# A change to a kernel

A Trainium2 kernel in raw Bass. Each change is traced through the code before it is run; then its result is given, and at the end why.

## The inputs

From the reference program:

~~~python
kernel_name = 'mk_flamingo_gated_d1_seqx_r8_4a287d'
~~~

The reference program's inputs, by name, type and shape:

~~~text
x: float32 [8, 128, 256]
ctx_2048: float32 [8, 128, 256]
g_xattn: float32 [1]
g_ffn: float32 [1]
L0_xattn_ssm_kernel: float32 [16, 256]
L0_xattn_D: float32 [16]
L0_ffn_gating_w: float32 [256, 8]
L0_ffn_w1: float32 [8, 256, 1024]
L0_ffn_b1: float32 [8, 1024]
L0_ffn_w2: float32 [8, 1024, 256]
L0_ffn_b2: float32 [8, 256]
~~~

## The kernel

This version passes the check below. Parts that the changes do not touch are left out, as marked.

~~~python
from contextlib import ExitStack
import concourse.bass as bass
from concourse import mybir
F32 = mybir.dt.float32
F32R = mybir.dt.float32r
F16 = mybir.dt.float16
BF16 = mybir.dt.bfloat16
I32 = mybir.dt.int32
U32 = mybir.dt.uint32
ALU = mybir.AluOpType
ACT = mybir.ActivationFunctionType
AX_X = mybir.AxisListType.X
P = 128
HEAD_DIM = 8
TOP_K = 2
LN_EPS = 1e-5
NORM_EPS = 1e-8
OUT_OF_BOUNDS = 8192.0
def wait_for(engine, semaphore, value):
    if not isinstance(value, int) or value > 0:
        engine.wait_ge(semaphore, value)
def build_gated_block(nc, x, ctx, g_xattn, g_ffn, ssm_kernel, D_skip, gating_w, w1, b1, w2, b2, out):
    B, S, DM = x.shape
    H, L = ssm_kernel.shape
    E, _, HID = w1.shape
    HALVES = DM // P
    T = B * S
    CAP = -(-T * TOP_K * 5 // (E * 4))
    SLOTS = E * CAP
    TILES = SLOTS // P
    PAIRS = E // 2
    TPP = TILES // PAIRS
    CH = HID // P
    KVW = B * HEAD_DIM * HEAD_DIM
    HEAD_RING = 4
    KV_RING = 2
    SKEW = 2
    PROD_RING = 4
    HEAD_LOOPS = H // HEAD_RING
    GB = B // 2
    ENDS = 4
    EB = B // ENDS
    assert S == P and H * HEAD_DIM == P and L == DM and HALVES == 2 and KVW == 512
    assert 2 * CAP == TPP * P and TPP == 5 and CH == 8
    ROW = P + L
    skewed = nc.dram_tensor("skewed_kernels", (H, P * (ROW + 1)), F32, kind="Internal").ap()
    tokens_dram = nc.dram_tensor("tokens_dram", (T, DM), F32, kind="Internal").ap()
    picks_dram = nc.dram_tensor("picks_dram", (TOP_K * T, DM), F32, kind="Internal").ap()
    with ExitStack() as stack:
        def sb(name, shape, dt=F32):
            return stack.enter_context(nc.sbuf_tensor(name, shape, dt))
        def ps(name, shape, dt=F32):
            return stack.enter_context(nc.psum_tensor(name, shape, dt))
        def sem(name):
            return stack.enter_context(nc.semaphore(name))
        x_sb = sb("x_sb", [P, B, DM])
        ctx_sb = sb("ctx_sb", [P, B, DM])
        xn_sb = sb("xn_sb", [P, B, DM])
        ctxT = sb("ctxT", [P, HALVES, B, P])
        qT = sb("qT", [P, HALVES, B, P])
        attnT = sb("attnT", [P, HALVES, B, P])
# ... lines 62 to 64 left out
        kv_space = sb("kv_space", [P, KV_RING * HALVES * KVW])
        kv = [kv_space[:, i * HALVES * KVW:(i + 1) * HALVES * KVW].rearrange("p (k c) -> p k c", k=HALVES)
              for i in range(KV_RING)]
        prod = [sb(f"prod{i}", [P, KVW]) for i in range(PROD_RING)]
        xnT = [kv_space[:, i * GB * S:(i + 1) * GB * S] for i in range(HALVES)]
        logitsT = sb("logitsT", [E, GB * S])
        ident = sb("ident", [P, P])
        gate_sb = sb("gate_sb", [P, HALVES, E])
        bias_rows = sb("bias_rows", [E * (CH + HALVES), P])
        biasT = sb("biasT", [P, E * (CH + HALVES)])
        gates2 = sb("gates2", [P, 2])
        tanh2 = sb("tanh2", [P, 2])
        stats = sb("stats", [P, B, 6])
        moments = sb("moments", [P, B, 2])
        rstd = sb("rstd", [P, B])
        minus_half = sb("minus_half", [P, B])
        neg_mean = sb("neg_mean", [P, B])
        shift = sb("shift", [P, GB])
        NR = TOP_K * B
        POOL_HOTS = 4
        expert_iota = sb("expert_iota", [P, E])
# ... lines 86 to 88 left out
        before = sb("before", [P, P], BF16)
        ones = sb("ones", [P, P], BF16)
        logits = sb("logits", [P, B, E])
        small = sb("small", [P, 4, B])
# ... lines 93 to 108 left out
        tile_ids = sb("tile_ids", [P, NR, TILES], F16)
        col_hot = sb("col_hot", [P, NR, P], F16)
# ... lines 111 to 119 left out
        in_hi = [sb(f"in_hi{a}", [P, HALVES, CAP], F32R) for a in range(2)]
        in_lo = [sb(f"in_lo{a}", [P, HALVES, CAP], F32R) for a in range(2)]
        hid = [sb(f"hid{i}", [P, CAP]) for i in range(2)]
        HR = 4
        hid_hi = [sb(f"hid_hi{i}", [P, CAP], F32R) for i in range(HR)]
        hid_lo = [sb(f"hid_lo{i}", [P, CAP], F32R) for i in range(HR)]
        outT = qT[:].rearrange("p k b c -> p (k b c)")[:, 0:HALVES * 2 * CAP].rearrange("p (k s) -> p k s", k=HALVES)
# ... lines 127 to 129 left out
        bank = [ps(f"bank{i}", [P, 512]) for i in range(8)]
        conv_bank = bank[0:4]
        turn_bank = bank[4:6]
        misc_bank = bank[6]
        pos_bank = bank[7]
        up_bank = bank[0:2]
        down_bank = [bank[2:4], bank[4:6]]
        back_bank = bank[6]
# ... lines 138 to 140 left out
        x_loaded = [sem(f"x_loaded{q}") for q in range(2)]
# ... lines 142 to 146 left out
        consts_made = sem("consts_made")
        dve_step = sem("dve_step")
        pool_step = sem("pool_step")
        act_step = sem("act_step")
        turned = sem("turned")
        turn_out = sem("turn_out")
        variance_ready = sem("variance_ready")
        rstd_ready = sem("rstd_ready")
        shift_ready = sem("shift_ready")
        q_ready = sem("q_ready")
        kv_ready = sem("kv_ready")
        kv_used = sem("kv_used")
        conv_ready = sem("conv_ready")
        conv_used = sem("conv_used")
        multiplied = sem("multiplied")
        summed = sem("summed")
        back_turned = sem("back_turned")
        x2_ready = sem("x2_ready")
        xn_ready = [sem(f"xn_ready{q}") for q in range(2)]
        xn_stored = sem("xn_stored")
        xn_turned = sem("xn_turned")
        xnT_ready = sem("xnT_ready")
        gated = sem("gated")
        logitsT_ready = sem("logitsT_ready")
        logits_turned = sem("logits_turned")
        tanh_ready = sem("tanh_ready")
        shifted = sem("shifted")
        exp_ready = sem("exp_ready")
# ... lines 175 to 206 left out
        def row_bank(t, alone):
            return turn_in if alone and t % 2 else back_bank
        INPUTS_AT = (2, 6)
        SPLITS_AT = 2
        PIECES = 4
        PW = HALVES * HID // PIECES
        def w1_block(t, k, c):
            return t[:, k * HID + c * P:k * HID + (c + 1) * P]
        def w2_block(t, c, m):
            return t[:, c * DM + m * P:c * DM + (m + 1) * P]
# ... lines 217 to 228 left out
            def skew(n):
                heads = slice(SKEW * n, SKEW * (n + 1))
                dst = bass.AP(skewed.tensor, SKEW * n * P * (ROW + 1),
                              [[P * (ROW + 1), SKEW], [ROW + 1, P], [1, ROW]])
                sp.dma_start(dst, kern_sb[heads, :].unsqueeze(1).broadcast_to([SKEW, P, ROW])
                             ).then_inc(kern_in_dram[n], 16)
            def load_toeplitz(j, ring):
                for i in range(HEAD_RING):
                    if not ring and i % SKEW == 0:
                        sp.wait_ge(kern_in_dram[i // SKEW], 16)
                    if ring:
                        sp.wait_ge(kv_used, HEAD_RING * (j - 1) + i + 1)
                    src = skewed[bass.ds(HEAD_RING * j + i, 1), 0:P * ROW].rearrange("a (m l) -> (a m) l", m=P)
                    sp.dma_start(toep[i][:], src[:, P:P + L]).then_inc(toep_loaded[i], 16)
# ... lines 243 to 254 left out
            def load_weights(g, a):
                n = 2 * g + a
                sp.dma_start(w_raw[a][0][:].rearrange("p (k h) -> p k h", k=HALVES),
                             w1[bass.ds(n, 1)].rearrange("e (k p) h -> p (e k) h", p=P)
                             ).then_inc(w_loaded[a][0], 16)
                sp.dma_start(w_raw[a][1][:].rearrange("p (c d) -> p c d", c=CH),
                             w2[bass.ds(n, 1)].rearrange("e (c p) d -> p (e c) d", p=P)
                             ).then_inc(w_loaded[a][1], 16)
# ... lines 263 to 295 left out
        def _(pool):
            nc.gpsimd.memset(ident[:], 0.0).then_inc(pool_step, 1)
            nc.gpsimd.memset(ones[:], 1.0).then_inc(pool_step, 1)
            pool.wait_ge(pool_step, 2)
            nc.gpsimd.affine_select(out=ident[:], in_=ident[:], pattern=[[-1, P]], compare_op=ALU.not_equal,
                                    fill=1.0, base=0, channel_multiplier=1).then_inc(consts_made, 1)
            nc.gpsimd.affine_select(out=before[:], in_=ones[:], pattern=[[1, P]], compare_op=ALU.is_gt,
                                    fill=0.0, base=0, channel_multiplier=-1).then_inc(consts_made, 1)
            nc.gpsimd.iota(expert_iota[:], [[1, E]], base=0, channel_multiplier=0,
                           allow_small_or_imprecise_dtypes=True).then_inc(consts_made, 1)
            nc.gpsimd.iota(tile_iota[:], [[1, TILES]], base=0, channel_multiplier=0,
                           allow_small_or_imprecise_dtypes=True).then_inc(consts_made, 1)
            nc.gpsimd.iota(col_iota[:], [[1, P]], base=0, channel_multiplier=0,
                           allow_small_or_imprecise_dtypes=True).then_inc(consts_made, 1)
            nc.gpsimd.iota(item_id[:], [[S, B], [T, TOP_K]], base=1, channel_multiplier=1,
                           allow_small_or_imprecise_dtypes=True).then_inc(consts_made, 1)
            nc.gpsimd.memset(minus_half[:], -0.5).then_inc(pool_step, 1)
            nc.gpsimd.memset(zeros[:], 0.0).then_inc(zeroed, 1)
            def make_kv(j, first):
                for i in range(HEAD_RING):
                    h = HEAD_RING * j + i
                    if not first or i >= KV_RING:
                        pool.wait_ge(kv_used, h - KV_RING + 1)
                    for half in range(HALVES):
                        c = ctxT[:, half, :, bass.ds(HEAD_DIM * h, HEAD_DIM)]
                        shape = [P, B, HEAD_DIM, HEAD_DIM]
                        nc.gpsimd.tensor_tensor(
                            kv[i % KV_RING][:, half, :].rearrange("p (b j i) -> p b j i", b=B, j=HEAD_DIM),
                            c.unsqueeze(3).broadcast_to(shape), c.unsqueeze(2).broadcast_to(shape),
                            ALU.mult).then_inc(kv_ready, 1)
            def inverse_deviation(count):
                pool.wait_ge(variance_ready, count)
                group = slice(GB * ((count - 1) % 2), GB * ((count - 1) % 2 + 1))
                nc.gpsimd.tensor_tensor(rstd[:, group], rstd[:, group], minus_half[:, group], ALU.pow
                                        ).then_inc(rstd_ready, 1)
# ... lines 331 to 337 left out
            def w2_piece(n, a, q):
                pool.wait_ge(w_hi_ready, 2 * PIECES * n + PIECES + q + 1)
                cols = slice(q * PW, (q + 1) * PW)
                nc.gpsimd.tensor_tensor(w_lo[a][1][:, cols], w_raw[a][1][:, cols],
                                        w_hi[a][1][:, cols].bitcast(F32), ALU.subtract).then_inc(w2_lo_ready, 1)
            last_token = nc.gpsimd.to_reg(T - 1)
            last_pick = nc.gpsimd.to_reg(TOP_K * T - 1)
            def gather(g, tiles):
                for t in tiles:
                    nc.gpsimd.indirect_dma_start(
                        gathered[:, t, :], None, tokens_dram,
                        bass.IndirectOffsetOnAxis(ap=source_row[:, TPP * g + t:TPP * g + t + 1], axis=0),
                        bounds_check=last_token, oob_is_err=False).then_inc(gather_a if t < 3 else gather_b, 16)
            def scatter(g, t):
                pool.wait_ge(row_ready, TPP * g + t + 1)
                nc.gpsimd.indirect_dma_start(
                    picks_dram, bass.IndirectOffsetOnAxis(ap=target_row[:, TPP * g + t:TPP * g + t + 1], axis=0),
                    rows[:, t, :], None,
                    bounds_check=last_pick, oob_is_err=False).then_inc(scattered, 16)
            for q in range(PIECES):
                w2_piece(0, 0, q)
            inverse_deviation(3)
            pool.wait_ge(rstd_ready, 3)
            nc.gpsimd.tensor_tensor(shift[:], neg_mean[:, 0:GB], rstd[:, 0:GB], ALU.mult).then_inc(shift_ready, 1)
            inverse_deviation(4)
            pool.wait_ge(slot_col_ready, 1)
            for r in range(NR - POOL_HOTS, NR):
                nc.gpsimd.tensor_scalar(col_hot[:, r, :], col_iota[:], slot_col[:, r // TOP_K, r % TOP_K:r % TOP_K + 1], None,
                                        ALU.is_equal).then_inc(pool_hots, 1)
            pool.wait_ge(xn_stored, 16 * 2)
            pool.wait_ge(rows_known, 2)
            gather(0, range(TPP))
            pool.wait_ge(picks_zeroed, 16 * TOP_K)
            for g in range(PAIRS):
                for q in range(PIECES):
# ... lines 373 to 375 left out
                if g < PAIRS - 1:
                    pool.wait_ge(in_turned, HALVES * (2 * g + 2))
                    gather(g + 1, range(TPP))
                for q in range(PIECES):
# ... lines 380 to 386 left out
        def _(pe):
            def turn(use, src, half, b0):
                wait_for(pe, turn_out, use - 1)
                for q in range(4):
                    b = b0 + q
                    last = pe.transpose(turn_bank[use % 2][:, q * P:(q + 1) * P],
                                        src[:, b, half * P:(half + 1) * P], ident[:])
                last.then_inc(turned, 1)
            pe.wait_ge(consts_made, 1)
            use = 0
            for b0 in (0, GB):
                pe.wait_ge(ctx_loaded[b0 // GB], 16)
                for half in range(HALVES):
                    turn(use, ctx_sb, half, b0)
                    use += 1
            for b0 in (0, GB):
                pe.wait_ge(q_ready, b0 + GB)
                for half in range(HALVES):
                    turn(use, xn_sb, half, b0)
                    use += 1
            pe.wait_ge(consts_loaded, 16 * 5)
            NB = E * (CH + HALVES)
            pe.transpose(misc_bank[:, 0:NB], bias_rows[:], ident[0:NB, 0:NB]).then_inc(turned, 1)
            def convolve(j, first):
                for i in range(HEAD_RING):
                    h = HEAD_RING * j + i
                    pe.wait_ge(toep_loaded[i], 16 * (j + 1))
                    pe.wait_ge(kv_ready, HALVES * (h + 1))
                    y0, y1 = conv_bank[2 * (i % 2)], conv_bank[2 * (i % 2) + 1]
                    k = kv[i % KV_RING]
                    if not first or i >= 2:
                        pe.wait_ge(conv_used, HALVES * (h - 1))
                    pe.matmul(y0[:], toep[i][:, 0:P], k[:, 0, :], start=True, stop=True).then_inc(conv_ready, 1)
                    pe.matmul(y1[:], toep[i][:, P:L], k[:, 0, :], start=True, stop=False)
                    pe.matmul(y1[:], toep[i][:, 0:P], k[:, 1, :], start=False, stop=True).then_inc(kv_used, 1)
            convolve(0, True)
            with pe.Fori(1, HEAD_LOOPS) as j:
                convolve(j, False)
            pe.wait_ge(summed, HALVES * H)
            for b in range(B):
                for half in range(HALVES):
                    last = pe.transpose(conv_bank[b // 2][:, (b % 2) * DM + half * P:(b % 2) * DM + (half + 1) * P],
                                        attnT[:, half, b, :], ident[:])
                last.then_inc(back_turned, 1)
            pe.wait_ge(turn_out, 8)
            for q in range(2):
                pe.wait_ge(xn_ready[q], GB)
                for half in range(HALVES):
                    if q == 1:
                        pe.wait_ge(xnT_ready, half + 1)
                    for b in range(GB):
                        last = pe.transpose(turn_bank[half][:, b * S:(b + 1) * S],
                                            xn_sb[:, q * GB + b, half * P:(half + 1) * P], ident[:])
                    last.then_inc(xn_turned, 1)
                for half in range(HALVES):
                    pe.wait_ge(xnT_ready, HALVES * q + half + 1)
                    last = pe.matmul(pos_bank[0:E, :], gate_sb[:, half, :], xnT[half],
                                     start=(half == 0), stop=(half == HALVES - 1))
                last.then_inc(gated, 1)
                pe.wait_ge(logitsT_ready, q + 1)
                for b in range(GB):
                    col = 256 + (q * GB + b) * E
                    last = pe.transpose(misc_bank[:, col:col + E], logitsT[:, b * S:(b + 1) * S], ident[0:E, 0:E])
            last.then_inc(logits_turned, 1)
            pe.wait_ge(taken_ready, 1)
            flat = taken[:].rearrange("p b e -> p (b e)")
            for b in range(B - 1):
# ... lines 454 to 459 left out
            for r in range(NR):
                if r < NR - POOL_HOTS:
                    pe.wait_ge(dve_hots, r + 1)
                else:
                    pe.wait_ge(pool_hots, r - (NR - POOL_HOTS) + 1)
                last = pe.matmul(misc_bank[:, 128:128 + TILES], col_hot[:, r, :], tile_ids[:, r, :],
                                 start=(r == 0), stop=(r == NR - 1))
            last.then_inc(table_ready, 1)
            def inputs(g, a, half):
                if half == 0:
                    pe.wait_ge(gather_a, 16 * 3 * (g + 1))
                    if a == 1:
                        pe.wait_ge(gather_b, 16 * 2 * (g + 1))
                wait_for(pe, in_lo_ready, HALVES * (2 * g + a))
                if half == 1:
                    wait_for(pe, row_ready, TPP * g - 3)
                if a == 0:
                    pieces = [(0, 0, P, 0), (1, 0, P, P), (2, 0, P // 2, 2 * P)]
                else:
                    pieces = [(3, 0, P, P // 2), (4, 0, P, P // 2 + P), (2, P // 2, P, 0)]
                for t, p0, p1, col in pieces:
                    last = pe.transpose(in_bank[half][:, col:col + p1 - p0],
                                        gathered[p0:p1, t, half * P:(half + 1) * P], ident[p0:p1, p0:p1])
                last.then_inc(in_turned, 1)
# ... lines 484 to 509 left out
            def back(g, t, alone=False):
                if t == 0:
                    pe.wait_ge(outT_ready, 2 * g + 1)
                if t == 2:
                    pe.wait_ge(outT_ready, 2 * g + 2)
                if t == 2 and not alone:
                    pe.wait_ge(in_lo_ready, HALVES * (2 * g + 4))
                wait_for(pe, row_ready, TPP * g + t - (1 if alone else 0))
                for half in range(HALVES):
                    last = pe.transpose(row_bank(t, alone)[:, half * P:(half + 1) * P],
                                        outT[:, half, t * P:(t + 1) * P], ident[:])
                last.then_inc(out_turned, 1)
            def pair(g, first, last):
                for a in range(2):
                    n = 2 * g + a
                    for c in range(CH):
                        up(n, a, c)
                        if c >= 2:
                            down(n, a, c - 2)
                        elif a == 1 or not first:
                            down(n - 1, 1 - a, c + CH - 2)
                        if a == 0 and not first and 3 <= c < 6:
                            back(g - 1, c - 1)
                        if a == 1 and 3 <= c < 5:
                            back(g, c - 3)
                        if c == INPUTS_AT[a] and not (last and a == 1):
                            for half in range(HALVES):
                                inputs(g + a, 1 - a, half)
            pe.wait_ge(rows_known, 2)
            inputs(0, 0, 0)
            inputs(0, 0, 1)
            pair(0, True, False)
            with pe.Fori(1, PAIRS - 1) as g:
# ... lines 543 to 549 left out
        def _(act):
            for use in range(8):
                dst, half, b0 = (ctxT if use < 4 else qT), use % 2, GB * (use // 2 % 2)
                act.wait_ge(turned, use + 1)
                nc.scalar.copy(dst[:, half, b0:b0 + GB, :].rearrange("p b c -> p (b c)"),
                               turn_bank[use % 2][:]).then_inc(turn_out, 1)
            act.wait_ge(consts_loaded, 16 * 5)
            nc.scalar.activation(tanh2[:], gates2[:], ACT.Tanh).then_inc(tanh_ready, 1)
            act.wait_ge(turned, 9)
            nc.scalar.copy(biasT[:], misc_bank[:, 0:E * (CH + HALVES)]).then_inc(act_step, 1)
            def split(g, a, piece):
                m, q = piece // PIECES, piece % PIECES
                n = 2 * g + a
                if q == 0:
                    act.wait_ge(w_loaded[a][m], 16 * (g + 1))
                    if m == 0:
                        wait_for(act, up_done, CH * (n - 1))
                    else:
                        wait_for(act, down_done, CH * (n - 1))
                cols = slice(q * PW, (q + 1) * PW)
                nc.scalar.copy(w_hi[a][m][:, cols], w_raw[a][m][:, cols]).then_inc(w_hi_ready, 1)
            def input_high(g, a, half):
                n2 = 2 * (2 * g + a) + half
                act.wait_ge(in_turned, n2 + 1)
                if half == 0:
                    wait_for(act, up_done, CH * (2 * g + a - 1))
                nc.scalar.copy(in_hi[a][:, half, :], in_bank[half][:, 0:CAP]).then_inc(in_hi_ready, 1)
            def hidden(n, c):
                act.wait_ge(up_done, CH * n + c + 1)
                wait_for(act, hid_lo_ready, CH * n + c - 1)
                nc.scalar.activation(hid[c % 2][:], up_bank[c % 2][:, 0:CAP], ACT.Relu,
                                     bias=biasT[:, bass.ds(CH * n + c, 1)]).then_inc(hid_ready, 1)
            def output(n, a, g):
                act.wait_ge(down_done, CH * (n + 1))
                wait_for(act, out_turned, TPP * g)
                for m in range(HALVES):
                    last = nc.scalar.activation(outT[:, m, a * CAP:(a + 1) * CAP], down_bank[a][m][:, 0:CAP],
                                                ACT.Identity, bias=biasT[:, bass.ds(E * CH + HALVES * n + m, 1)])
                last.then_inc(outT_ready, 1)
            for piece in range(2 * PIECES):
                split(0, 0, piece)
            act.wait_ge(shift_ready, 1)
            for b in range(GB):
                nc.scalar.activation(xn_sb[:, b, :], x_sb[:, b, :], ACT.Identity, bias=shift[:, b:b + 1],
                                     scale=rstd[:, b:b + 1]).then_inc(xn_ready[0], 1)
            for q in range(2):
                for half in range(HALVES):
                    act.wait_ge(xn_turned, HALVES * q + half + 1)
                    if q == 1:
                        act.wait_ge(gated, 1)
                    nc.scalar.copy(xnT[half], turn_bank[half][:]).then_inc(xnT_ready, 1)
                act.wait_ge(gated, q + 1)
                nc.scalar.copy(logitsT[:], pos_bank[0:E, :]).then_inc(logitsT_ready, 1)
            act.wait_ge(shifted, 1)
            nc.scalar.activation(probs[:], logits[:], ACT.Exp).then_inc(exp_ready, 1)
            act.wait_ge(act_step, 1)
            input_high(0, 0, 0)
            input_high(0, 0, 1)
            def pair(g, first, last):
                for a in range(2):
                    n = 2 * g + a
                    for c in range(CH):
                        hidden(n, c)
                        if c == 1 and (a == 1 or not first):
                            output(n - 1, 1 - a, g if a == 1 else g - 1)
                        if c >= 1 and not (last and a == 1):
                            g2, a2 = (g, 1) if a == 0 else (g + 1, 0)
                            if c == INPUTS_AT[a]:
                                for half in range(HALVES):
                                    input_high(g2, a2, half)
                            if 0 <= c - SPLITS_AT < PIECES:
                                split(g2, a2, 2 * (c - SPLITS_AT))
                                split(g2, a2, 2 * (c - SPLITS_AT) + 1)
# ... lines 623 to 628 left out
        def _(dve):
            steps = [0]
            def step(ins):
                steps[0] += 1
                ins.then_inc(dve_step, 1)
                dve.wait_ge(dve_step, steps[0])
            step(nc.vector.memset(kern_sb[:, 0:P], 0.0))
            dve.wait_ge(kern_loaded, 32)
            nc.vector.tensor_tensor(kern_sb[:, P:P + 1], kern_sb[:, P:P + 1], D_sb[:], ALU.add
                                    ).then_inc(kern_padded, 1)
            def statistics(group):
                for b in group:
                    last = nc.vector.bn_stats(stats[:, b, :], x_sb[:, b, :])
                step(last)
                for b in group:
                    last = nc.vector.bn_aggr(moments[:, b, :], stats[:, b, :])
                step(last)
                cols = slice(group[0], group[-1] + 1)
                nc.vector.tensor_scalar(neg_mean[:, cols], moments[:, cols, 0], -1.0, None, ALU.mult)
                nc.vector.tensor_scalar(rstd[:, cols], moments[:, cols, 1], LN_EPS, None, ALU.add
                                        ).then_inc(variance_ready, 1)
            def normalize(group, count, ready):
                dve.wait_ge(rstd_ready, count)
                for b in group:
                    nc.vector.tensor_scalar(xn_sb[:, b, :], x_sb[:, b, :], moments[:, b, 0:1], rstd[:, b:b + 1],
                                            ALU.subtract, ALU.mult).then_inc(ready, 1)
            groups = [range(q * GB, (q + 1) * GB) for q in range(2)]
            for q in range(2):
                dve.wait_ge(x_loaded[q], 16)
                statistics(groups[q])
            for q in range(2):
                normalize(groups[q], q + 1, q_ready)
            ITEMS = HALVES * HEAD_RING
            product = [t[:].rearrange("p (b j i) -> p b j i", b=B, j=HEAD_DIM) for t in prod]
            def multiply(j, k, first):
                h, half = HEAD_RING * j + k // HALVES, k % HALVES
                dve.wait_ge(kv_used if half else conv_ready, h + 1)
                if not first or k >= PROD_RING:
                    dve.wait_ge(summed, ITEMS * j + k - PROD_RING + 1)
                q = qT[:, half, :, bass.ds(HEAD_DIM * h, HEAD_DIM)]
                nc.vector.tensor_tensor(
                    product[k % PROD_RING], conv_bank[k % 4][:].rearrange("p (b j i) -> p b j i", b=B, j=HEAD_DIM),
                    q.unsqueeze(2).broadcast_to([P, B, HEAD_DIM, HEAD_DIM]), ALU.mult).then_inc(conv_used, 1)
            def add_up(j, k):
                h, half = HEAD_RING * j + k // HALVES, k % HALVES
                dve.wait_ge(conv_used, ITEMS * j + k + 1)
                nc.vector.tensor_reduce(attnT[:, half, :, bass.ds(HEAD_DIM * h, HEAD_DIM)],
                                        product[k % PROD_RING],
                                        AX_X, ALU.add).then_inc(summed, 1)
            def attend(j, first):
                for k in range(ITEMS):
                    multiply(j, k, first)
                    if k > 0:
                        add_up(j, k - 1)
                    elif not first:
                        add_up(j - 1, ITEMS - 1)
            dve.wait_ge(turn_out, 8)
            attend(0, True)
            with dve.Fori(1, HEAD_LOOPS) as j:
                attend(j, False)
            add_up(HEAD_LOOPS - 1, ITEMS - 1)
            dve.wait_ge(tanh_ready, 1)
            for q in range(2):
                for b in groups[q]:
                    dve.wait_ge(back_turned, 2 * (b // 2) + 2)
                    last = nc.vector.scalar_tensor_tensor(
                        out=x_sb[:, b, :], in0=conv_bank[b // 2][:, (b % 2) * DM:(b % 2 + 1) * DM],
                        scalar=tanh2[:, 0:1], in1=x_sb[:, b, :], op0=ALU.mult, op1=ALU.add)
                step(last)
                statistics(groups[q])
            normalize(groups[1], 4, xn_ready[1])
            def w1_split(g, a, q):
                n = 2 * g + a
                dve.wait_ge(w_hi_ready, 2 * PIECES * n + q + 1)
                cols = slice(q * PW, (q + 1) * PW)
                nc.vector.tensor_tensor(w_lo[a][0][:, cols], w_raw[a][0][:, cols],
                                        w_hi[a][0][:, cols].bitcast(F32), ALU.subtract).then_inc(w1_lo_ready, 1)
            for q in range(PIECES):
                w1_split(0, 0, q)
            dve.wait_ge(logits_turned, 1)
            lg = misc_bank[:, 256:256 + B * E].rearrange("p (b e) -> p b e", b=B)
            bc = [P, B, E]
            step(nc.vector.tensor_reduce(small[:, 0, :], lg, AX_X, ALU.max))
            nc.vector.tensor_tensor(logits[:], lg, small[:, 0, :].unsqueeze(2).broadcast_to(bc), ALU.subtract
                                    ).then_inc(shifted, 1)
            dve.wait_ge(exp_ready, 1)
            step(nc.vector.tensor_reduce(small[:, 1, :], probs[:], AX_X, ALU.add))
            step(nc.vector.reciprocal(small[:, 2, :], small[:, 1, :]))
# ... lines 717 to 723 left out
            nc.vector.tensor_copy(chosen[:], top8_at[:, :, 0:TOP_K])
            dve.wait_ge(consts_made, 6)
            bke = [P, B, TOP_K, E]
            step(nc.vector.tensor_tensor(onehot[:], top8_at[:, :, 0:TOP_K].unsqueeze(3).broadcast_to(bke),
# ... lines 728 to 743 left out
            nc.vector.tensor_tensor(tile_ids[:], tile_hot[:],
                                    item_id[:].rearrange("p b k -> p (b k)").unsqueeze(2).broadcast_to(bt),
                                    ALU.mult).then_inc(tiles_marked, 1)
            dve.wait_ge(slot_col_ready, 1)
            for r in range(NR - POOL_HOTS):
                nc.vector.tensor_scalar(col_hot[:, r, :], col_iota[:], slot_col[:, r // TOP_K, r % TOP_K:r % TOP_K + 1], None,
                                        ALU.is_equal).then_inc(dve_hots, 1)
            dve.wait_ge(table_ready, 1)
            table = misc_bank[:, 128:128 + TILES]
            nc.vector.tensor_scalar(table_a[:], table, float(T), -float(T), ALU.is_gt, ALU.mult)
            nc.vector.tensor_scalar(table_b[:], table, 1.0, -1.0, ALU.max, ALU.add)
            step(nc.vector.tensor_scalar(table_c[:], table, 0.0, OUT_OF_BOUNDS, ALU.is_equal, ALU.mult))
            nc.vector.tensor_tensor(source_row[:], table_b[:], table_a[:], ALU.add).then_inc(rows_known, 1)
            nc.vector.tensor_tensor(target_row[:], table_c[:], table_b[:], ALU.add).then_inc(rows_known, 1)
            both = top8[:, :, 0:TOP_K]
            step(nc.vector.tensor_reduce(small[:, 3, :], both, AX_X, ALU.add))
# ... lines 760 to 762 left out
            step(nc.vector.tensor_tensor(weight[:], both, small[:, 3, :].unsqueeze(2).broadcast_to([P, B, TOP_K]),
                                         ALU.mult))
            step(nc.vector.tensor_tensor(weight[:], weight[:], dropped[:], ALU.mult))
            def input_low(g, a, half):
                n2 = 2 * (2 * g + a) + half
                dve.wait_ge(in_hi_ready, n2 + 1)
                nc.vector.tensor_tensor(in_lo[a][:, half, :], in_bank[half][:, 0:CAP],
                                        in_hi[a][:, half, :].bitcast(F32), ALU.subtract).then_inc(in_lo_ready, 1)
            def hidden_split(n, c):
                dve.wait_ge(hid_ready, CH * n + c + 1)
                wait_for(dve, down_done, CH * n + c - HR + 1)
                nc.vector.tensor_copy(hid_hi[c % HR][:], hid[c % 2][:]).then_inc(hid_hi_ready, 1)
                dve.wait_ge(hid_hi_ready, CH * n + c + 1)
                nc.vector.tensor_tensor(hid_lo[c % HR][:], hid[c % 2][:], hid_hi[c % HR][:].bitcast(F32),
                                        ALU.subtract).then_inc(hid_lo_ready, 1)
            def row_tile(g, t, alone=False):
                dve.wait_ge(out_turned, TPP * g + t + 1)
                if t == 0:
                    wait_for(dve, scattered, 16 * TPP * g)
                nc.vector.tensor_copy(rows[:, t, :], row_bank(t, alone)[:, 0:DM]).then_inc(row_ready, 1)
            input_low(0, 0, 0)
            input_low(0, 0, 1)
            def pair(g, first, last):
                for a in range(2):
                    n = 2 * g + a
                    for c in range(CH):
                        hidden_split(n, c)
                        if a == 0 and not first and 3 <= c < 6:
                            row_tile(g - 1, c - 1)
                        if a == 1 and 3 <= c < 5:
                            row_tile(g, c - 3)
                        if c >= 1 and not (last and a == 1):
                            g2, a2 = (g, 1) if a == 0 else (g + 1, 0)
                            if c == INPUTS_AT[a]:
                                for half in range(HALVES):
                                    input_low(g2, a2, half)
                            if 0 <= c - SPLITS_AT < PIECES:
                                w1_split(g2, a2, c - SPLITS_AT)
# ... lines 801 to 806 left out
            def first_pick(b):
                nc.vector.scalar_tensor_tensor(out=x_sb[:, b, :], in0=picks[0][:, b, :],
                                               scalar=weight[:, b, 0:1], in1=x_sb[:, b, :],
                                               op0=ALU.mult, op1=ALU.add).then_inc(first_added, 1)
            def second_pick(b):
                dve.wait_ge(first_added, b + 1)
                nc.vector.scalar_tensor_tensor(out=xn_sb[:, b, :], in0=picks[1][:, b, :],
                                               scalar=weight[:, b, 1:2], in1=x_sb[:, b, :],
                                               op0=ALU.mult, op1=ALU.add).then_inc(result_ready, 1)
            for q in range(ENDS):
                dve.wait_ge(picks_loaded[q], 16 * TOP_K)
                for b in range(q * EB, (q + 1) * EB):
                    first_pick(b)
                for b in range(q * EB, (q + 1) * EB):
                    second_pick(b)
_INS = ['x', 'ctx_2048', 'g_xattn', 'g_ffn', 'L0_xattn_ssm_kernel', 'L0_xattn_D', 'L0_ffn_gating_w',
        'L0_ffn_w1', 'L0_ffn_b1', 'L0_ffn_w2', 'L0_ffn_b2']
def kernel(**inputs):
# ... lines 825 to 829 left out
    for name in _INS:
        a = np.ascontiguousarray(inputs[name])
        arrays[f"in_{name}"] = a
        args.append(nc.dram_tensor(f"in_{name}", a.shape, mybir.dt.from_np(a.dtype), kind="ExternalInput").ap())
    out = nc.dram_tensor("out", arrays["in_x"].shape, F32, kind="ExternalOutput").ap()
# ... lines 835 to 838 left out
~~~

## The check

Each version is built for the chip and then run in the instruction-level simulator with its race detector on. The run must end, and the outputs must be finite and agree with the reference within bounds. A version can fail by a data race, a semaphore race, a deadlock, NaN or inf, wrong values, a read of memory that it has not written, or a refusal by the build. The simulator fills memory that was never written with NaN and refuses most reads of bytes that still belong to an earlier tile. The race detector takes semaphore waits and drains, with what follows from them, as order. Queue order serves between TensorE's matmuls and transposes, except in the row-tile case below; on another engine it does not order a compute instruction's write after an earlier compute instruction's read, whatever the distance. It also counts as data races, when nothing orders them, two engines on one PSUM bank and 32-partition quadrant, reads included; two matmuls from different row tiles of one tiling mode into one bank and quadrant; and two Pool instructions in which different Q7 cores both read or both write the same 16 partitions, the cores being counted from each operand's start partition. A wait on an engine's compute instruction covers its earlier compute instructions. Most reads of SBUF or PSUM bytes last written under another tensor's name are refused, padding included.

## Change 1, to the kernel above

~~~diff
--- before.py
+++ after.py
@@ -66,8 +66,6 @@
         kv = [kv_space[:, i * HALVES * KVW:(i + 1) * HALVES * KVW].rearrange("p (k c) -> p k c", k=HALVES)
               for i in range(KV_RING)]
         prod = [sb(f"prod{i}", [P, KVW]) for i in range(PROD_RING)]
-        xnT = [kv_space[:, i * GB * S:(i + 1) * GB * S] for i in range(HALVES)]
-        logitsT = sb("logitsT", [E, GB * S])
         ident = sb("ident", [P, P])
         gate_sb = sb("gate_sb", [P, HALVES, E])
         bias_rows = sb("bias_rows", [E * (CH + HALVES), P])
@@ -79,7 +77,10 @@
         rstd = sb("rstd", [P, B])
         minus_half = sb("minus_half", [P, B])
         neg_mean = sb("neg_mean", [P, B])
-        shift = sb("shift", [P, GB])
+        shift = sb("shift", [P, B])
+        deviation = sb("deviation", [P, B])
+        gate_c = sb("gate_c", [P, HALVES, E])
+        scaled_gate = sb("scaled_gate", [P, HALVES, E])
         NR = TOP_K * B
         POOL_HOTS = 4
         expert_iota = sb("expert_iota", [P, E])
@@ -120,6 +121,8 @@
         in_hi = [sb(f"in_hi{a}", [P, HALVES, CAP], F32R) for a in range(2)]
         in_lo = [sb(f"in_lo{a}", [P, HALVES, CAP], F32R) for a in range(2)]
         hid = [sb(f"hid{i}", [P, CAP]) for i in range(2)]
+        ones_f = hid[0][:, 0:P]
+        scaled_ident = hid[1][:, 0:P]
         HR = 4
         hid_hi = [sb(f"hid_hi{i}", [P, CAP], F32R) for i in range(HR)]
         hid_lo = [sb(f"hid_lo{i}", [P, CAP], F32R) for i in range(HR)]
@@ -130,8 +133,9 @@
         bank = [ps(f"bank{i}", [P, 512]) for i in range(8)]
         conv_bank = bank[0:4]
         turn_bank = bank[4:6]
-        misc_bank = bank[6]
-        pos_bank = bank[7]
+        x2_bank = [bank[6], bank[7], bank[4], bank[5]]
+        gate_bank = bank[0]
+        pos_bank = bank[1]
         up_bank = bank[0:2]
         down_bank = [bank[2:4], bank[4:6]]
         back_bank = bank[6]
@@ -153,22 +157,20 @@
         variance_ready = sem("variance_ready")
         rstd_ready = sem("rstd_ready")
         shift_ready = sem("shift_ready")
+        gate_summed = sem("gate_summed")
+        gate_centered = sem("gate_centered")
+        gate_scaled = sem("gate_scaled")
         q_ready = sem("q_ready")
         kv_ready = sem("kv_ready")
         kv_used = sem("kv_used")
         conv_ready = sem("conv_ready")
         conv_used = sem("conv_used")
-        multiplied = sem("multiplied")
         summed = sem("summed")
-        back_turned = sem("back_turned")
         x2_ready = sem("x2_ready")
+        x2_kept = sem("x2_kept")
         xn_ready = [sem(f"xn_ready{q}") for q in range(2)]
         xn_stored = sem("xn_stored")
-        xn_turned = sem("xn_turned")
-        xnT_ready = sem("xnT_ready")
         gated = sem("gated")
-        logitsT_ready = sem("logitsT_ready")
-        logits_turned = sem("logits_turned")
         tanh_ready = sem("tanh_ready")
         shifted = sem("shifted")
         exp_ready = sem("exp_ready")
@@ -310,6 +312,7 @@
             nc.gpsimd.iota(item_id[:], [[S, B], [T, TOP_K]], base=1, channel_multiplier=1,
                            allow_small_or_imprecise_dtypes=True).then_inc(consts_made, 1)
             nc.gpsimd.memset(minus_half[:], -0.5).then_inc(pool_step, 1)
+            nc.gpsimd.memset(ones_f, 1.0).then_inc(consts_made, 1)
             nc.gpsimd.memset(zeros[:], 0.0).then_inc(zeroed, 1)
             def make_kv(j, first):
                 for i in range(HEAD_RING):
@@ -356,10 +359,12 @@
                     bounds_check=last_pick, oob_is_err=False).then_inc(scattered, 16)
             for q in range(PIECES):
                 w2_piece(0, 0, q)
-            inverse_deviation(3)
-            pool.wait_ge(rstd_ready, 3)
-            nc.gpsimd.tensor_tensor(shift[:], neg_mean[:, 0:GB], rstd[:, 0:GB], ALU.mult).then_inc(shift_ready, 1)
-            inverse_deviation(4)
+            for q in range(2):
+                inverse_deviation(3 + q)
+                pool.wait_ge(rstd_ready, 3 + q)
+                part = slice(q * GB, (q + 1) * GB)
+                nc.gpsimd.tensor_tensor(shift[:, part], neg_mean[:, part], rstd[:, part], ALU.mult
+                                        ).then_inc(shift_ready, 1)
             pool.wait_ge(slot_col_ready, 1)
             for r in range(NR - POOL_HOTS, NR):
                 nc.gpsimd.tensor_scalar(col_hot[:, r, :], col_iota[:], slot_col[:, r // TOP_K, r % TOP_K:r % TOP_K + 1], None,
@@ -392,7 +397,13 @@
                     last = pe.transpose(turn_bank[use % 2][:, q * P:(q + 1) * P],
                                         src[:, b, half * P:(half + 1) * P], ident[:])
                 last.then_inc(turned, 1)
+            def place_x(q):
+                pe.wait_ge(x_loaded[q], 16)
+                for b in range(q * GB, (q + 1) * GB):
+                    pe.matmul(x2_bank[b // 2][:, (b % 2) * DM:(b % 2 + 1) * DM], ident[:], x_sb[:, b, :],
+                              start=(b % 2 == 0), stop=False, skip_group_check=True)
             pe.wait_ge(consts_made, 1)
+            place_x(0)
             use = 0
             for b0 in (0, GB):
                 pe.wait_ge(ctx_loaded[b0 // GB], 16)
@@ -406,7 +417,14 @@
                     use += 1
             pe.wait_ge(consts_loaded, 16 * 5)
             NB = E * (CH + HALVES)
-            pe.transpose(misc_bank[:, 0:NB], bias_rows[:], ident[0:NB, 0:NB]).then_inc(turned, 1)
+            pe.wait_ge(turn_out, 7)
+            pe.transpose(turn_bank[0][:, 0:NB], bias_rows[:], ident[0:NB, 0:NB]).then_inc(turned, 1)
+            pe.wait_ge(consts_made, 7)
+            pe.wait_ge(turn_out, 8)
+            for half in range(HALVES):
+                last = pe.matmul(turn_bank[1][:, 0:E], ones_f, gate_sb[:, half, :],
+                                 start=(half == 0), stop=(half == HALVES - 1))
+            last.then_inc(gate_summed, 1)
             def convolve(j, first):
                 for i in range(HEAD_RING):
                     h = HEAD_RING * j + i
@@ -422,32 +440,26 @@
             convolve(0, True)
             with pe.Fori(1, HEAD_LOOPS) as j:
                 convolve(j, False)
-            pe.wait_ge(summed, HALVES * H)
-            for b in range(B):
+            pe.wait_ge(act_step, 1)
+            pe.wait_ge(gate_centered, 1)
+            place_x(1)
+            pe.wait_ge(gate_scaled, 2)
+            for q in range(2):
                 for half in range(HALVES):
-                    last = pe.transpose(conv_bank[b // 2][:, (b % 2) * DM + half * P:(b % 2) * DM + (half + 1) * P],
-                                        attnT[:, half, b, :], ident[:])
-                last.then_inc(back_turned, 1)
-            pe.wait_ge(turn_out, 8)
-            for q in range(2):
-                pe.wait_ge(xn_ready[q], GB)
-                for half in range(HALVES):
-                    if q == 1:
-                        pe.wait_ge(xnT_ready, half + 1)
-                    for b in range(GB):
-                        last = pe.transpose(turn_bank[half][:, b * S:(b + 1) * S],
-                                            xn_sb[:, q * GB + b, half * P:(half + 1) * P], ident[:])
-                    last.then_inc(xn_turned, 1)
-                for half in range(HALVES):
-                    pe.wait_ge(xnT_ready, HALVES * q + half + 1)
-                    last = pe.matmul(pos_bank[0:E, :], gate_sb[:, half, :], xnT[half],
-                                     start=(half == 0), stop=(half == HALVES - 1))
-                last.then_inc(gated, 1)
-                pe.wait_ge(logitsT_ready, q + 1)
-                for b in range(GB):
-                    col = 256 + (q * GB + b) * E
-                    last = pe.transpose(misc_bank[:, col:col + E], logitsT[:, b * S:(b + 1) * S], ident[0:E, 0:E])
-            last.then_inc(logits_turned, 1)
+                    pe.wait_ge(summed, HALVES * (H - 1) + half + 1)
+                    for b in range(q * GB, (q + 1) * GB):
+                        col = (b % 2) * DM + half * P
+                        last = pe.matmul(x2_bank[b // 2][:, col:col + P], attnT[:, half, b, :], scaled_ident,
+                                         start=False, stop=(b % 2 == 1 and half == 1), skip_group_check=True)
+                        if half == 1:
+                            last.then_inc(x2_ready, 1)
+            for part, (rows_on, gate) in enumerate(((attnT, scaled_gate), (qT, gate_c))):
+                for b in range(B):
+                    for half in range(HALVES):
+                        col = (part * B + b) * E
+                        last = pe.matmul(gate_bank[:, col:col + E], rows_on[:, half, b, :], gate[:, half, :],
+                                         start=(part == b == half == 0), stop=(half == 1), skip_group_check=True)
+            last.then_inc(gated, 1)
             pe.wait_ge(taken_ready, 1)
             flat = taken[:].rearrange("p b e -> p (b e)")
             for b in range(B - 1):
@@ -462,7 +474,7 @@
                     pe.wait_ge(dve_hots, r + 1)
                 else:
                     pe.wait_ge(pool_hots, r - (NR - POOL_HOTS) + 1)
-                last = pe.matmul(misc_bank[:, 128:128 + TILES], col_hot[:, r, :], tile_ids[:, r, :],
+                last = pe.matmul(gate_bank[:, 128:128 + TILES], col_hot[:, r, :], tile_ids[:, r, :],
                                  start=(r == 0), stop=(r == NR - 1))
             last.then_inc(table_ready, 1)
             def inputs(g, a, half):
@@ -536,6 +548,7 @@
                             for half in range(HALVES):
                                 inputs(g + a, 1 - a, half)
             pe.wait_ge(rows_known, 2)
+            pe.wait_ge(x2_kept, B // 2)
             inputs(0, 0, 0)
             inputs(0, 0, 1)
             pair(0, True, False)
@@ -556,7 +569,12 @@
             act.wait_ge(consts_loaded, 16 * 5)
             nc.scalar.activation(tanh2[:], gates2[:], ACT.Tanh).then_inc(tanh_ready, 1)
             act.wait_ge(turned, 9)
-            nc.scalar.copy(biasT[:], misc_bank[:, 0:E * (CH + HALVES)]).then_inc(act_step, 1)
+            nc.scalar.copy(biasT[:], turn_bank[0][:, 0:E * (CH + HALVES)]).then_inc(act_step, 1)
+            act.wait_ge(tanh_ready, 1)
+            nc.scalar.activation(scaled_ident, ident[:], ACT.Identity, scale=tanh2[:, 0:1]).then_inc(gate_scaled, 1)
+            act.wait_ge(gate_centered, 1)
+            nc.scalar.activation(scaled_gate[:], gate_c[:], ACT.Identity, scale=tanh2[:, 0:1]
+                                 ).then_inc(gate_scaled, 1)
             def split(g, a, piece):
                 m, q = piece // PIECES, piece % PIECES
                 n = 2 * g + a
@@ -588,20 +606,19 @@
                 last.then_inc(outT_ready, 1)
             for piece in range(2 * PIECES):
                 split(0, 0, piece)
-            act.wait_ge(shift_ready, 1)
-            for b in range(GB):
-                nc.scalar.activation(xn_sb[:, b, :], x_sb[:, b, :], ACT.Identity, bias=shift[:, b:b + 1],
-                                     scale=rstd[:, b:b + 1]).then_inc(xn_ready[0], 1)
-            for q in range(2):
-                for half in range(HALVES):
-                    act.wait_ge(xn_turned, HALVES * q + half + 1)
-                    if q == 1:
-                        act.wait_ge(gated, 1)
-                    nc.scalar.copy(xnT[half], turn_bank[half][:]).then_inc(xnT_ready, 1)
-                act.wait_ge(gated, q + 1)
-                nc.scalar.copy(logitsT[:], pos_bank[0:E, :]).then_inc(logitsT_ready, 1)
+            def normalize(q):
+                act.wait_ge(shift_ready, q + 1)
+                for b in range(q * GB, (q + 1) * GB):
+                    nc.scalar.activation(xn_sb[:, b, :], x2_bank[b // 2][:, (b % 2) * DM:(b % 2 + 1) * DM],
+                                         ACT.Identity, bias=shift[:, b:b + 1], scale=rstd[:, b:b + 1]
+                                         ).then_inc(xn_ready[q], 1)
+            normalize(0)
             act.wait_ge(shifted, 1)
             nc.scalar.activation(probs[:], logits[:], ACT.Exp).then_inc(exp_ready, 1)
+            normalize(1)
+            for i in range(B // 2):
+                nc.scalar.copy(x_sb[:, 2 * i:2 * i + 2, :].rearrange("p b d -> p (b d)"), x2_bank[i][:]
+                               ).then_inc(x2_kept, 1)
             act.wait_ge(act_step, 1)
             input_high(0, 0, 0)
             input_high(0, 0, 1)
@@ -636,9 +653,15 @@
             dve.wait_ge(kern_loaded, 32)
             nc.vector.tensor_tensor(kern_sb[:, P:P + 1], kern_sb[:, P:P + 1], D_sb[:], ALU.add
                                     ).then_inc(kern_padded, 1)
-            def statistics(group):
+            def of_batch(source, b):
+                if source is x_sb:
+                    return x_sb[:, b, :]
+                return source[b // 2][:, (b % 2) * DM:(b % 2 + 1) * DM]
+            def statistics(group, source):
                 for b in group:
-                    last = nc.vector.bn_stats(stats[:, b, :], x_sb[:, b, :])
+                    if source is not x_sb:
+                        dve.wait_ge(x2_ready, b + 1)
+                    last = nc.vector.bn_stats(stats[:, b, :], of_batch(source, b))
                 step(last)
                 for b in group:
                     last = nc.vector.bn_aggr(moments[:, b, :], stats[:, b, :])
@@ -655,9 +678,14 @@
             groups = [range(q * GB, (q + 1) * GB) for q in range(2)]
             for q in range(2):
                 dve.wait_ge(x_loaded[q], 16)
-                statistics(groups[q])
+                statistics(groups[q], x_sb)
             for q in range(2):
                 normalize(groups[q], q + 1, q_ready)
+            nc.vector.reciprocal(deviation[:], rstd[:])
+            dve.wait_ge(gate_summed, 1)
+            nc.vector.scalar_tensor_tensor(
+                out=gate_c[:], in0=turn_bank[1][:, 0:E].unsqueeze(1).broadcast_to([P, HALVES, E]),
+                scalar=-1.0 / DM, in1=gate_sb[:], op0=ALU.mult, op1=ALU.add).then_inc(gate_centered, 1)
             ITEMS = HALVES * HEAD_RING
             product = [t[:].rearrange("p (b j i) -> p b j i", b=B, j=HEAD_DIM) for t in prod]
             def multiply(j, k, first):
@@ -687,29 +715,24 @@
             with dve.Fori(1, HEAD_LOOPS) as j:
                 attend(j, False)
             add_up(HEAD_LOOPS - 1, ITEMS - 1)
-            dve.wait_ge(tanh_ready, 1)
             for q in range(2):
-                for b in groups[q]:
-                    dve.wait_ge(back_turned, 2 * (b // 2) + 2)
-                    last = nc.vector.scalar_tensor_tensor(
-                        out=x_sb[:, b, :], in0=conv_bank[b // 2][:, (b % 2) * DM:(b % 2 + 1) * DM],
-                        scalar=tanh2[:, 0:1], in1=x_sb[:, b, :], op0=ALU.mult, op1=ALU.add)
-                step(last)
-                statistics(groups[q])
-            normalize(groups[1], 4, xn_ready[1])
+                statistics(groups[q], x2_bank)
             def w1_split(g, a, q):
                 n = 2 * g + a
                 dve.wait_ge(w_hi_ready, 2 * PIECES * n + q + 1)
                 cols = slice(q * PW, (q + 1) * PW)
                 nc.vector.tensor_tensor(w_lo[a][0][:, cols], w_raw[a][0][:, cols],
                                         w_hi[a][0][:, cols].bitcast(F32), ALU.subtract).then_inc(w1_lo_ready, 1)
-            for q in range(PIECES):
-                w1_split(0, 0, q)
-            dve.wait_ge(logits_turned, 1)
-            lg = misc_bank[:, 256:256 + B * E].rearrange("p (b e) -> p b e", b=B)
+            dve.wait_ge(gated, 1)
             bc = [P, B, E]
-            step(nc.vector.tensor_reduce(small[:, 0, :], lg, AX_X, ALU.max))
-            nc.vector.tensor_tensor(logits[:], lg, small[:, 0, :].unsqueeze(2).broadcast_to(bc), ALU.subtract
+            of_attn, of_queries = (gate_bank[:, part * B * E:(part + 1) * B * E].rearrange("p (b e) -> p b e", b=B)
+                                   for part in range(2))
+            step(nc.vector.tensor_tensor(logits[:], of_queries, deviation[:].unsqueeze(2).broadcast_to(bc), ALU.mult))
+            step(nc.vector.tensor_tensor(logits[:], of_attn, logits[:], ALU.add))
+            dve.wait_ge(rstd_ready, 4)
+            step(nc.vector.tensor_tensor(logits[:], logits[:], rstd[:].unsqueeze(2).broadcast_to(bc), ALU.mult))
+            step(nc.vector.tensor_reduce(small[:, 0, :], logits[:], AX_X, ALU.max))
+            nc.vector.tensor_tensor(logits[:], logits[:], small[:, 0, :].unsqueeze(2).broadcast_to(bc), ALU.subtract
                                     ).then_inc(shifted, 1)
             dve.wait_ge(exp_ready, 1)
             step(nc.vector.tensor_reduce(small[:, 1, :], probs[:], AX_X, ALU.add))
@@ -749,7 +772,7 @@
                 nc.vector.tensor_scalar(col_hot[:, r, :], col_iota[:], slot_col[:, r // TOP_K, r % TOP_K:r % TOP_K + 1], None,
                                         ALU.is_equal).then_inc(dve_hots, 1)
             dve.wait_ge(table_ready, 1)
-            table = misc_bank[:, 128:128 + TILES]
+            table = gate_bank[:, 128:128 + TILES]
             nc.vector.tensor_scalar(table_a[:], table, float(T), -float(T), ALU.is_gt, ALU.mult)
             nc.vector.tensor_scalar(table_b[:], table, 1.0, -1.0, ALU.max, ALU.add)
             step(nc.vector.tensor_scalar(table_c[:], table, 0.0, OUT_OF_BOUNDS, ALU.is_equal, ALU.mult))
@@ -763,6 +786,8 @@
             step(nc.vector.tensor_tensor(weight[:], both, small[:, 3, :].unsqueeze(2).broadcast_to([P, B, TOP_K]),
                                          ALU.mult))
             step(nc.vector.tensor_tensor(weight[:], weight[:], dropped[:], ALU.mult))
+            for q in range(PIECES):
+                w1_split(0, 0, q)
             def input_low(g, a, half):
                 n2 = 2 * (2 * g + a) + half
                 dve.wait_ge(in_hi_ready, n2 + 1)
@@ -813,6 +838,7 @@
                 nc.vector.scalar_tensor_tensor(out=xn_sb[:, b, :], in0=picks[1][:, b, :],
                                                scalar=weight[:, b, 1:2], in1=x_sb[:, b, :],
                                                op0=ALU.mult, op1=ALU.add).then_inc(result_ready, 1)
+            dve.wait_ge(x2_kept, B // 2)
             for q in range(ENDS):
                 dve.wait_ge(picks_loaded[q], 16 * TOP_K)
                 for b in range(q * EB, (q + 1) * EB):
~~~

### Trace

1. The diff, in order.
 - SBUF: `xnT` and `logitsT` go. `shift` widens to [P, B]. `deviation`, `gate_c` and `scaled_gate` are new. `ones_f` and `scaled_ident` are views of `hid[0]` and `hid[1]`.
 - PSUM: `misc_bank` goes. `x2_bank` = banks 6, 7, 4, 5, `gate_bank` = bank 0, `pos_bank` = bank 1.
 - Semaphores: `gate_summed`, `gate_centered`, `gate_scaled` and `x2_kept` are added. `multiplied`, `back_turned`, `xn_turned`, `xnT_ready`, `logitsT_ready` and `logits_turned` are removed.
 - Pool: memset of `ones_f`; `shift` for both halves.
 - PE: `place_x`, bias transpose into bank 4, column sum of the gate into bank 5, attention accumulated onto x in `x2_bank`, gate matmuls into bank 0, slot table into bank 0, a wait on `x2_kept`.
 - ACT: bias copy from bank 4, `scaled_ident`, `scaled_gate`, `normalize(q)` from PSUM, copies back to `x_sb`.
 - DVE: `statistics(group, source)`, `reciprocal`, `gate_c`, new logits chain, `w1_split` moved later, a wait on `x2_kept`.

2. `ones_f` and `scaled_ident`. Pool writes `ones_f` with the seventh `consts_made` increment, and PE waits `consts_made` 7 before reading. ACT writes `scaled_ident` after `tanh_ready` 1, and PE waits `gate_scaled` 2. Can `hidden` overwrite `hid` too early? ACT's `hidden(0, 0)` needs `up_done`, whose PE matmul comes after both reads, so PE completion covers them.

3. Early PSUM. `place_x(0)` covers b = 0..3: bank 6 for b 0, 1 and bank 7 for b 2, 3. For b = 0, `start=True` clears the bits of the whole bank and writes columns 0:256. For b = 1, `start=False` finds clear bits in columns 256:512 and overwrites. The later attention matmuls find set bits and add, which is the rule the Trainium skill gives under "PSUM — Partial Sum Buffer". No printed line uses banks 6 or 7 between the two phases.

4. Banks 4 and 5. The bias transpose into bank 4 waits `turn_out` 7, which covers ACT's read for use 6. The sum into bank 5 waits `turn_out` 8. `place_x(1)` rewrites both banks after `act_step` 1 (ACT read bank 4) and `gate_centered` 1 (DVE read bank 5). Those orders hold.

5. Arithmetic. `gate_c` is the gate minus its column mean over DM, so each column sums to zero. Then gate_c applied to x is deviation times gate_c on the first normalized x, and the second mean drops out. The DVE chain computes rstd × (attn part + deviation × query part), as that requires. `deviation` is read from `rstd` after `rstd_ready` 2, and `statistics` rewrites `rstd` only after `step` waits that cover the read.

6. Bank 0. The gate matmuls write it while `conv_bank[0]` might still be read by DVE. The last `summed` wait is HALVES*(H-1)+2 = 2H, and the final `add_up` follows every `multiply`, so the reads are finished. The table matmul into columns 128 onward comes after `taken_ready`, downstream of the logits reads.

7. The attention accumulation, run by hand. For q = 0, half = 0, PE writes b 0..3 without an increment. For half = 1:
 - b = 0 writes bank 6, columns 128:256, and raises `x2_ready` to 1.
 - b = 1 writes bank 6, columns 384:512, and raises it to 2.
 - b = 2 and b = 3 write bank 7, for 3 and 4.
For q = 1, b 4, 5 write bank 4 and b 6, 7 write bank 5, for 5 to 8.

8. The reader: `dve.wait_ge(x2_ready, b + 1)` and then `bn_stats` on `of_batch(source, b)`. Does the wait for b = 0 cover the whole bank? It passes at 1, and DVE reads bank 6, columns 0:256. PE's next instruction is the b = 1, half = 1 matmul into bank 6, columns 384:512. No PE wait stands between them, and DVE's wait covers nothing after the first increment. Columns differ, but bank and all four quadrants coincide. The Trainium skill on PSUM says that a TensorE write and a VectorE read of one bank and quadrant collide even at disjoint columns, and that guarding must be by bank. The removed code waited `back_turned` for `2 * (b // 2) + 2`, that is both batches of a bank.

9. Could another wait order that pair? Before `bn_stats` b = 0, DVE has waited on `conv_used` within `add_up(HEAD_LOOPS - 1, ITEMS - 1)`, on its own earlier work and on older semaphores. None concerns the b = 1 matmul. In the other direction, PE waited `summed` 2H before it, which precedes `bn_stats`. The pair is unordered. The same holds for b = 2 against 3 (bank 7), 4 against 5 (bank 4) and 6 against 7 (bank 5). For odd b the wait takes in the last write of the bank.

10. ACT's `normalize(0)` reads banks 6 and 7 after `shift_ready` 1. That follows `variance_ready` 3, set after DVE waited `x2_ready` 4, so both banks are complete. DVE is by then on banks 4, 5 or 0. `normalize(1)` needs `shift_ready` 2, after `x2_ready` 8. The copies to `x_sb` come after that, so PE's and DVE's reads of `x_sb` are done.

11. Deadlock. ACT waits `shifted` between the two normalizations. DVE reaches it through `gated` and `rstd_ready` 4, and Pool needs only `variance_ready` 4 for that. PE reaches `gated` without ACT's normalization. `w1_split` now precedes `input_low`, and its `w_hi_ready` comes from earlier ACT splits. No cycle appears. `inputs(0, 0, 0)` waits `x2_kept` 4, which equals the four copies. The uses in the left-out lines cannot be checked.

12. Weighing. Layout, accumulation flags, algebra and the other handoffs hold on the printed lines. The gap in step 8 is a missing order in program text, so it does not depend on timing luck: a DVE read of bank 6 against PE's next write of bank 6, first met at b = 0 in `statistics(groups[0], x2_bank)`. The forecast is a data race of the PSUM bank kind, ahead of any effect on values.

Verdict before the run: it fails with a data race (chance of passing: 4 in 100).

### Result

The version failed with a data race.

~~~text
PsumBankConflict: PSUM bank conflict (core 0): DVE READ(bank6) and the earlier PE WRITE(bank6) both use PSUM bank 6, partitions 0-31, and nothing orders them: the earlier instruction is PE instruction #97 and engine DVE is only synchronized with PE instructions through #96.
Prior Instruction I-614 :  PE Matmult out=[dt.float32@bank6_set+384:[[512, 128], [1, 128]]] in=[dt.float32@hid1_set:[[320, 128], [1, 128]], dt.float32@attnT_set+1152:[[2048, 128], [1, 128]]] start_tensor_calc=False stop_tensor_calc=True tile_size=(128, 128) tile_position=(0, 0)  update:S[x2_ready]++1
Current Instruction I-2350 : DVE BNStats wait:S[x2_ready]>=1 out=[dt.float32@stats_set:[[48, 128], [1, 6]]] in=[dt.float32@bank6_set:[[512, 128], [1, 256]]] 
~~~

## Trying a fix

Step 8 found it: PE #97 is the b = 1, half = 1 matmul (`attnT_set+1152`, `bank6_set+384`), while `BNStats` waits only `x2_ready` 1, hence #96. Step 9's other even-b pairs share the slip, so the wait must cover both batches of each bank.

~~~diff
--- before.py
+++ after.py
@@ -661,5 +661,5 @@
                 for b in group:
                     if source is not x_sb:
-                        dve.wait_ge(x2_ready, b + 1)
+                        dve.wait_ge(x2_ready, 2 * (b // 2) + 2)
                     last = nc.vector.bn_stats(stats[:, b, :], of_batch(source, b))
                 step(last)
~~~

The waits become 2, 2, 4, 4, 6, 6, 8, 8, so each `bn_stats` follows PE's last write of its bank. PE raises `x2_ready` to 8 without needing these statistics, so no deadlock arises. The printed ACT reads follow `shift_ready`, and bank reuse follows `x2_kept`. The remaining risk is a second fault that the first hid, in a left-out use of a bank or buffer, or in the values. Chance of passing: 88 in 100.

The patched version passed the check.

The run confirms that the even-b waits were the fault the check named, and no second fault showed; the patched version was not run on a chip. The patch cures it: each `bn_stats` now follows both batches' matmuls on its bank. It gives up only the overlap of an even batch's statistics with the next batch's matmul, which shares that bank. The waits for odd b keep their values, and the printed lines show no other place to mend.

## Why change 1 failed

The rule that decides the case, in the check's text and in the Trainium skill's page "PSUM — Partial Sum Buffer", goes by bank and 32-partition quadrant, so disjoint columns do not help. Before the change, the `back_turned` wait took in both batches of a bank.

A chip would be exposed too (not run): the skill measures such a pair as `PSUM_COLLISION`, status 1004, with colliding readers mostly getting wrong data, here the second norm's statistics.

The trace in hindsight. Step 8 decided the case: it set the wait for b = 0 against "PE's next instruction", and the message names that pair. Step 7's values 1 and 2 for bank 6 recount correctly, and step 9's `summed` wait of 2H puts only DVE's last `add_up` and its earlier work before that matmul; it orders `bn_stats` and the matmul in neither direction. Step 9's pairs 2/3, 4/5 and 6/7 follow the same pattern; the repair covers them, though no message names them. The patched version keeps the x placement, the centred gate and the bank 0 handoffs, so its pass bears out, for the simulator, steps 2 to 6, 10 and 11, including the uses in left-out lines that step 11 could not check.

To carry over. When one engine reads a PSUM bank that another engine is filling, check that every write of the other engine to that bank and quadrant is ordered before the read or after it, not only the writes to the columns read. Here nothing made PE wait for the statistics, so a per-batch count was too early for the first batch of each bank.
